# A change to a kernel

A Trainium2 kernel in raw Bass. Each change is traced through the code before it is run; then its result is given, and at the end why.

## The inputs

From the reference program:

~~~python
kernel_name = 'mk_hybrid_d2_jaxref_r4_2a8d07'
~~~

The reference program's inputs, by name, type and shape:

~~~text
L0_attn_a_x: float32 [2, 2048, 256]
L0_attn_a_W_in: float32 [256, 512]
L0_attn_a_W_xproj: float32 [256, 128]
L0_attn_a_W_dt: float32 [64, 256]
L0_attn_a_b_dt: float32 [256]
L0_attn_a_W_out: float32 [256, 256]
L0_attn_a_b_out: float32 [256]
L0_attn_a_W_res: float32 [256, 32]
L0_attn_a_A_log: float32 [16]
L0_attn_b_attn_W: float32 [256, 512]
L0_attn_b_attn_b: float32 [512]
L0_attn_b_freq_W: float32 [512, 64]
L0_attn_b_freq_b: float32 [64]
L0_attn_b_out_W: float32 [128, 256]
L0_attn_b_out_b: float32 [256]
L0_attn_b_proj_W: float32 [256, 256]
L0_attn_b_proj_b: float32 [256]
L0_attn_b_identity: float32 [256]
L0_ffn_slot_init: float32 [64, 256]
L0_ffn_w1: float32 [512, 128]
L0_ffn_b1: float32 [128]
L0_ffn_w2: float32 [128, 64]
L0_ffn_b2: float32 [64]
L0_ffn_tau: float32 [1]
L0_ffn_Wih: float32 [768, 256]
L0_ffn_Whh: float32 [768, 256]
L0_ffn_bih: float32 [768]
L0_ffn_bhh: float32 [768]
L0_ffn_wq: float32 [256, 64]
L0_ffn_bq: float32 [64]
L0_ffn_wk: float32 [256, 64]
L0_ffn_bk: float32 [64]
L0_ffn_wv: float32 [256, 256]
L0_ffn_bv: float32 [256]
L0_ffn_ln_g: float32 [256]
L0_ffn_ln_b: float32 [256]
L0_ffn_wvp: float32 [256, 256]
L0_ffn_bvp: float32 [256]
L0_ffn_wo: float32 [256, 256]
L0_ffn_bo: float32 [256]
L1_attn_a_W_in: float32 [1024, 256]
L1_attn_a_conv_w: float32 [512, 4]
L1_attn_a_conv_b: float32 [512]
L1_attn_a_k_ssm: float32 [512, 1024]
L1_attn_a_D_skip: float32 [512]
L1_attn_a_W_out: float32 [256, 512]
L1_attn_b_Wq: float32 [256, 256]
L1_attn_b_Wk: float32 [256, 256]
L1_attn_b_Wv: float32 [256, 256]
L1_attn_b_Wo: float32 [256, 256]
L1_ffn_W1: float32 [1024, 256]
L1_ffn_b1: float32 [1024]
L1_ffn_W2: float32 [256, 1024]
L1_ffn_b2: float32 [256]
~~~

## The kernel

This version passes the check below. Parts that the changes do not touch are left out, as marked.

~~~python
import numpy as np
from contextlib import ExitStack
import concourse.bass as bass
from concourse import mybir
F32 = mybir.dt.float32
I32 = mybir.dt.int32
ACT = mybir.ActivationFunctionType
ALU = mybir.AluOpType
AX = mybir.AxisListType
P = 128
B, T, D = 2, 2048, 256
NT = B * T // P
# ... lines 13 to 27 left out
    def sb(self, name, shape, dt=F32):
        return self.stack.enter_context(self.nc.sbuf_tensor(f"{self.name}_{name}", shape, dt))
    def ps(self, name, shape):
        return self.stack.enter_context(self.nc.psum_tensor(f"{self.name}_{name}", shape, F32))
    def sem(self, name):
        self.sems.append(self.nc.alloc_semaphore(f"{self.name}_{name}"))
        return self.sems[-1]
# ... lines 35 to 59 left out
def layernorm_phase(nc, env, name, natural=None, measured=False, early=None):
# ... lines 61 to 64 left out
    with Phase(nc, name) as ph:
# ... lines 66 to 77 left out
        with nc.Block() as block:
# ... lines 79 to 84 left out
            def _(dve):
# ... lines 86 to 93 left out
                def normalized(q):
# ... lines 95 to 97 left out
                    for t in quarter(q)[0::2]:
                        nc.vector.tensor_scalar(xn[:, t, :], x[:, t, :], mv[:, t, 0:1], rstd[:, t:t + 1], ALU.subtract, ALU.mult).then_inc(xn_vector, 1)
# ... lines 100 to 106 left out
            def _(act):
                nc.scalar.preload_act_table_set(EXP_LN)
                def roots(q):
                    tiles = slice(q * QT, (q + 1) * QT)
                    act.wait_ge(mv_done, (q + 1) * QT)
                    nc.scalar.activation(lnv[:, tiles], mv[:, tiles, 1], ACT.Ln, bias=env["ln_eps"][:, 0:1]).then_inc(ln_done, 1)
                    act.wait_ge(ln_done, q + 1)
                    nc.scalar.activation(rstd[:, tiles], lnv[:, tiles], ACT.Exp, scale=-0.5).then_inc(rstd_done, 1)
                def normalized(q):
                    act.wait_ge(shift_done, q + 1)
                    for t in quarter(q)[1::2]:
                        nc.scalar.activation(xn[:, t, :], x[:, t, :], ACT.Identity, scale=rstd[:, t:t + 1], bias=shift[:, t:t + 1]).then_inc(xn_scalar, 1)
# ... lines 119 to 143 left out
N, R = 16, 64
E = 4
J = D // E
CS = 32
PAD = 2 * CS
EPS_PHASE = 1e-10
EPS_MAG = 1e-8
LN2 = float(np.log(2.0))
H_START = 0.01
def scan_inputs_phase(nc, env):
    ins, xnT, table, gate = env["ins"], env["xnT"], env["table"], env["gate"]
    TURNS = TB
    DH = P
    TU = T // 4
    with Phase(nc, "prep") as ph:
        w_in = ph.sb("w_in", [P, KD, 2 * D])
        w_xp = ph.sb("w_xp", [P, KD, R + 4 * N])
        w_res = ph.sb("w_res", [P, KD, 2 * N])
        w_rep = ph.sb("w_rep", [P, KD, 6, N, E])
        w_dt = ph.sb("w_dt", [R + 1, D])
# ... lines 164 to 167 left out
        rT = ph.sb("rT", [R + 1, B, P])
# ... lines 169 to 173 left out
        dts = ph.sb("dts", [P, B, E, 2, J])
# ... lines 175 to 192 left out
        with nc.Block() as block:
            @block.sync
            def _(sp):
# ... lines 196 to 198 left out
                sp.dma_start(w_dt[0:R, :], ins["L0_attn_a_W_dt"]).then_inc(loaded, 16)
                sp.dma_start(w_dt[R:R + 1, :], ins["L0_attn_a_b_dt"].rearrange("(o e) -> o e", o=1)).then_inc(loaded, 16)
# ... lines 201 to 211 left out
            def _(pool):
# ... lines 213 to 215 left out
                nc.gpsimd.memset(rT[R:R + 1, :, :], 1.0).then_inc(rep_done, 1)
                pool.wait_ge(rep_done, 1)
                pool.wait_ge(loaded, 16 * 5)
                for k in range(KD):
                    for c in range(2):
                        for q, src in ((c, w_xp[:, k, R + c:R + 2 * N:2]), (2 + c, w_res[:, k, c:2 * N:2]),
                                       (4 + c, w_xp[:, k, R + 2 * N + c:R + 4 * N:2])):
                            nc.gpsimd.tensor_copy(w_rep[:, k, q, :, :], src.unsqueeze(2).to_broadcast([P, N, E])).then_inc(rep_done, 1)
# ... lines 224 to 228 left out
            def _(pe):
# ... lines 230 to 232 left out
                with pe.Fori(0, TURNS) as i:
# ... lines 234 to 247 left out
                    for k in range(KD):
                        last = nc.tensor.matmul(p_r[0:R, 0:B, :], w_xp[:, k, 0:R], xz[:, k, :, :], start=(k == 0), stop=(k == KD - 1))
                    last.then_inc(r_done, 1)
                    pe.wait_ge(tab_copied, i * 2 + 2)
                    for q in range(6):
                        for k in range(KD):
                            for b in range(B):
                                dst = (p_t0[b * N * E:(b + 1) * N * E, q, :] if q < 4 else p_t1[b * N * E:(b + 1) * N * E, q - 4, :])
# ... lines 256 to 264 left out
            def _(act):
# ... lines 266 to 268 left out
                with act.Fori(0, TURNS // 2) as pair:
                    for s in range(2):
# ... lines 271 to 280 left out
                        nc.scalar.activation(rT[0:R, :, :], p_r[0:R, 0:B, :], ACT.Copy).then_inc(r_copied, 1)
# ... lines 282 to 289 left out
                        nc.scalar.activation(e[:, :], absx[:, :], ACT.Exp, scale=-1.0).then_inc(exp_done, 1)
                        act.wait_ge(exp_done, i + 1)
                        nc.scalar.activation(big[:, :], e[:, :], ACT.Ln, bias=env["ones"][:, 0:1]).then_inc(log_done, 1)
                for u in range(T // TU):
                    act.wait_ge(unit_done, 4 * u + 4)
                    nc.scalar.activation(xrs[:, :], xsq[:, :], ACT.Ln, scale=2.0 ** 40).then_inc(root_done, 1)
                    act.wait_ge(root_done, 2 * u + 1)
                    nc.scalar.activation(xrs[:, :], xrs[:, :], ACT.Exp, scale=-0.5, bias=env["unit_bias"][:, 0:1]).then_inc(root_done, 1)
            @block.vector
            def _(dve):
                dve.sem_inc(dts_done, 2)
                with dve.Fori(0, TURNS // 2) as pair:
                    for s in range(2):
# ... lines 303 to 311 left out
                        nc.vector.tensor_scalar(small[:, :], e[:, :], 0.02, None, ALU.is_lt).then_inc(poly_done, 1)
                        dve.wait_ge(poly_done, i * 8 + 5)
                        nc.vector.tensor_tensor(poly[4][:, :], poly[3][:, :], e[:, :], ALU.mult).then_inc(poly_done, 1)
                        dve.wait_ge(poly_done, i * 8 + 6)
                        dve.wait_ge(log_done, i + 1)
                        dve.sem_inc(merged, 1)
                        nc.vector.copy_predicated(big[:, :], small[:, :].bitcast(I32), poly[4][:, :]).then_inc(poly_done, 1)
                        dve.wait_ge(poly_done, i * 8 + 7)
                        dve.wait_ge(stored, i * (16 * B) + 16)
                        nc.vector.scalar_tensor_tensor(
                            dts[:, :, :, 0, :].rearrange("p b e j -> p (b e) j"), p_dt[:, :].rearrange("p (f j) -> p f j", j=J), 0.0,
                            big[:, :].rearrange("p (f j) -> p f j", j=J), ALU.max, ALU.add).then_inc(poly_done, 1)
                        dve.wait_ge(poly_done, i * 8 + 8)
                        dve.wait_ge(silu_done, (i + 1) * 2 + 1)
                        nc.vector.tensor_tensor(
                            dts[:, :, :, 1, :].rearrange("p b e j -> p (b e) j"), dts[:, :, :, 0, :].rearrange("p b e j -> p (b e) j"),
                            xin[:, s, :, :].rearrange("p b (e j) -> p (b e) j", j=J), ALU.mult).then_inc(dts_done, 1)
                dve.wait_ge(tab_copied, 2 * TURNS + 2)
                for u in range(T // TU):
                    xr = [table[:, u * TU:(u + 1) * TU, 2 + c] for c in range(2)]
                    if u:
                        dve.wait_ge(soft_done, 2 * u)
                    nc.vector.tensor_scalar(xr0[:, :], xr[0], EPS_PHASE, None, ALU.add).then_inc(unit_done, 1)
                    nc.vector.tensor_tensor(xsq[:, :], xr[1], xr[1], ALU.mult).then_inc(unit_done, 1)
                    dve.wait_ge(unit_done, 4 * u + 2)
                    nc.vector.tensor_tensor(xrs[:, :], xr0[:, :], xr0[:, :], ALU.mult).then_inc(unit_done, 1)
                    dve.wait_ge(unit_done, 4 * u + 3)
                    nc.vector.tensor_tensor(xsq[:, :], xsq[:, :], xrs[:, :], ALU.add).then_inc(unit_done, 1)
# ... lines 340 to 347 stand in the diff
    ins, table, gate, gated = env["ins"], env["table"], env["gate"], env["xnT"]
    scratch = env["scratch"]
    NCH, CHUNKS = T // CS, 8
    YS, MASKS = CS // 4, 8
    TAB_STEP = 2
    SHIFT = 2.0 ** 10
    FINAL = {who: CS * len(order) for who, (order, _) in STEPS.items()}
    CLEARS = len(STEPS)
    LEAVERS = len(STEPS)
    with Phase(nc, "scan") as ph:
        step_in = ph.sb("step_in", [P, 2, CS, 2, J])
        tab = ph.sb("tab", [P, 2, CS, 6])
        c_masked = ph.sb("c_masked", [P, 2, CS, 2, 8])
        y_mask = ph.sb("y_mask", [P, 8])
        mean_mat = ph.sb("mean_mat", [P, 32])
        eps_row = ph.sb("eps_row", [1, 3])
        h_start = ph.sb("h_start", [P, 2])
        a_neg, a_log, a_pos = ph.sb("a_neg", [P, 1]), ph.sb("a_log", [P, 1]), ph.sb("a_pos", [P, 1])
# ... lines 366 to 384 stand in the diff
        def after(engine, who, name, par, k):
            if k < 0:
                par, k = 1 - par, CS - 1
            engine.wait_ge(counts[par][who], k * len(STEPS[who][0]) + STEPS[who][0].index(name) + 1)
        def before_step_0(engine, who):
            order, first = STEPS[who]
            engine.sem_inc(counts[1][who], FINAL[who] - (len(order) - order.index(first)))
        def leave(engine, k):
            if k == 1:
                engine.sem_inc(left, 1)
        def following(par, k):
            return (par, k + 1) if k < CS - 1 else (1 - par, 0)
        with nc.Block() as block:
            @block.sync
            def _(sp):
                sp.dma_start(y_mask[:, :], ins["c_y_mask"]).then_inc(const, 16)
                sp.dma_start(mean_mat[:, :], ins["c_mean"]).then_inc(const, 16)
                sp.dma_start(h_start[:, :], ins["c_h_start"]).then_inc(const, 16)
                a_src = ins["L0_attn_a_A_log"].unsqueeze(1).to_broadcast([N, E])
                for b in range(B):
                    sp.dma_start(a_log[b * N * E:(b + 1) * N * E, :], a_src).then_inc(const, 16)
                def load(par, t0):
                    for b in range(B):
                        for e in range(E):
                            src = scratch[b, bass.ds(t0, CS), e * 2 * J:(e + 1) * 2 * J].unsqueeze(0).to_broadcast([N, CS, 2 * J])
                            dst = step_in[b * N * E + e:(b + 1) * N * E:E, par, :, :, :].rearrange("p t f j -> p t (f j)")
                            sp.dma_start(dst, src).then_inc(dma_in[par], 16)
                load(0, 0)
                sp.sem_inc(cleared, CLEARS)
                with sp.Fori(0, NCH // CHUNKS) as i:
                    for q in range(CHUNKS):
# ... lines 416 to 422 left out
                        load(1 - par, (n + 1) * CS)
# ... lines 424 to 430 left out
            def _(pe):
                pe.wait_ge(const, 16 * 5)
                pe.wait_ge(start, 3)
                def carrier(par, slot):
                    for q in range(4):
                        rows = slice(32 * q, 32 * q + 32)
                        last = nc.tensor.matmul(p_car[slot][rows, 0:2], mean_mat[rows, :], hs[rows, :], start=False, stop=True)
                    last.then_inc(counts[par]["pe"], 1)
                def epsilon(slot, start=True):
                    nc.tensor.matmul(p_car[slot][:, 0:3], env["ones"][0:1, :], eps_row[:, :], start=start, stop=not start)
                epsilon(1)
                before_step_0(pe, "pe")
                after(pe, "dve", "h1", 1, CS - 1)
                carrier(1, 1)
                after(pe, "pe", "carrier", 1, CS - 1)
                pe.sem_inc(counts[1]["pe"], 1)
                epsilon(0)
                with pe.Fori(0, NCH // CHUNKS) as i:
                    for q in range(CHUNKS):
# ... lines 450 to 452 left out
                        pe.sem_inc(taken, 1)
                        for k in range(CS):
                            slot = k % 2
                            after(pe, "dve", "h1", par, k)
                            carrier(par, slot)
                            epsilon(1 - slot)
                            for half in range(2):
                                for comp in range(2):
                                    last = nc.tensor.matmul(p_y[par][J * half:J * half + J, k * 4:k * 4 + 4],
                                                            hb[:, slot, 2 - comp, :], c_masked[:, par, k, comp, 4 * half:4 * half + 4],
                                                            start=(comp == 0), stop=(comp == 1))
                            last.then_inc(counts[par]["pe"], 1)
                            leave(pe, k)
                epsilon(0, start=False)
            @block.scalar
            def _(act):
                nc.scalar.preload_act_table_set(EXP_LN)
                act.wait_ge(const, 16 * 5)
                act.wait_ge(start, 3)
                nc.scalar.activation(a_pos[:, :], a_log[:, :], ACT.Exp).then_inc(a_ready, 1)
                act.wait_ge(a_ready, 1)
                nc.scalar.activation(a_neg[:, :], a_pos[:, :], ACT.Copy, scale=-1.0).then_inc(a_ready, 1)
                act.wait_ge(a_ready, 2)
                def op(par, dst, src, func, **kw):
                    nc.scalar.activation(dst, src, func, **kw).then_inc(counts[par]["act"], 1)
                def after_state(par, k, slot):
                    after(act, "act", "th2", par, k)
# ... lines 480 to 499 stand in the diff
                    act.wait_ge(tab_in, n + 1)
                    nc.scalar.activation(c_masked[:, par, :, :, m], tab[:, par, :, 4:6], ACT.Copy, scale=y_mask[:, m:m + 1]).then_inc(mask_in, 1)
                copy_table(0, 0)
                for m in range(MASKS):
                    mask_table(0, 0, m)
                act.wait_ge(dma_in[0], DMAS * 16)
                nc.scalar.activation(alpha[:, 0, :], step_in[:, 0, 0, 0, :], ACT.Exp, scale=a_neg[:, 0:1]).then_inc(al_first, 1)
                before_step_0(act, "act")
                act.wait_ge(h_ready, 2)
                after_state(1, CS - 1, 1)
                with act.Fori(0, NCH // CHUNKS) as i:
                    for q in range(CHUNKS):
                        par, n = q % 2, i * CHUNKS + q
                        act.wait_ge(cleared, (n + 1) * CLEARS)
                        act.sem_inc(taken, 1)
                        for k in range(CS):
                            nxt, k_nxt = following(par, k)
                            if k == CS - 1:
                                act.wait_ge(dma_in[nxt], (i * (CHUNKS // 2) + (q + 1) // 2 + 1) * (DMAS * 16))
                            op(par, alpha[:, (k + 1) % 2, :], step_in[:, nxt, k_nxt, 0, :], ACT.Exp, scale=a_neg[:, 0:1])
                            if k == TAB_STEP:
                                copy_table(1 - par, (n + 1) * CS)
                            if TAB_STEP < k <= TAB_STEP + MASKS:
                                mask_table(1 - par, n + 1, k - TAB_STEP - 1)
                            after(act, "dve", "r2", par, k)
                            op(par, lr[:, :], r2[:, :], ACT.Ln, bias=EPS_MAG)
                            after(act, "act", "l", par, k)
                            op(par, M[:, :], lr[:, :], ACT.Exp, scale=0.5)
                            after(act, "dve", "n2", par, k)
                            op(par, ln2[:, :], n2[:, :], ACT.Ln, scale=SHIFT * SHIFT, bias=SHIFT * SHIFT * (EPS_PHASE * EPS_PHASE + 1e-24))
                            after(act, "act", "M", par, k)
                            op(par, E2[:, :], M[:, :], ACT.Exp, scale=-2.0)
                            after(act, "act", "ln2", par, k)
                            op(par, rsq[:, :], ln2[:, :], ACT.Exp, scale=-0.5, bias=float(np.log(2.0 * SHIFT)))
                            after(act, "act", "E", par, k)
                            op(par, L1[:, :], E2[:, :], ACT.Ln, bias=1.0)
                            after(act, "act", "L1", par, k)
                            op(par, R[:, :], L1[:, :], ACT.Exp, scale=-1.0)
                            after(act, "act", "R", par, k)
                            op(par, th2[:, :], R[:, :], ACT.Square, scale=2.0, bias=-1.0)
                            after_state(par, k, k % 2)
                            leave(act, k)
            @block.vector
            def _(dve):
                dve.wait_ge(const, 16 * 5)
                dve.wait_ge(start, 3)
                def tt(sem, out, a, b, op):
                    nc.vector.tensor_tensor(out, a, b, op).then_inc(sem, 1)
                def stt(sem, out, in0, scalar, in1, op0, op1, **kw):
                    nc.vector.scalar_tensor_tensor(out, in0, scalar, in1, op0, op1, **kw).then_inc(sem, 1)
                def b_products(sem, par, k):
                    for comp in range(2):
                        nc.vector.tensor_scalar(bx[:, comp, :], step_in[:, par, k, 1, :], tab[:, par, k, comp:comp + 1], None, ALU.mult).then_inc(sem, 1)
                def after_state(par, k, slot):
                    sem = counts[par]["dve"]
                    nxt, k_nxt = following(par, k)
                    after(dve, "dve", "h0", par, k)
# ... lines 557 to 573 stand in the diff
                    nc.vector.tensor_tensor(
                        gated[:, :, :].rearrange("p h (b t) -> p (h b) t", b=B)[:, :, bass.ds(t0 + t, YS)],
                        p_y[par][:, cols].rearrange("p (t m) -> p m t", m=4),
                        gate[:, :, :, :].rearrange("p h b t -> p (h b) t")[:, :, bass.ds(t0 + t, YS)], ALU.mult).then_inc(y_out, 1)
                dve.wait_ge(dma_in[0], DMAS * 16)
                dve.wait_ge(tab_in, 1)
                b_products(bx_first, 0, 0)
                dve.wait_ge(bx_first, 2)
                before_step_0(dve, "dve")
                sem = counts[1]["dve"]
                nc.vector.tensor_scalar(hs[:, :], h_start[:, :], float(J), None, ALU.mult).then_inc(h_ready, 1)
                nc.vector.tensor_copy(hb[:, 1, 2, :], h_start[:, 0:1].to_broadcast([P, J])).then_inc(sem, 1)
                dve.wait_ge(h_ready, 1)
                nc.vector.tensor_copy(hb[:, 1, 1, :], h_start[:, 1:2].to_broadcast([P, J])).then_inc(sem, 1)
# ... lines 588 to 593 stand in the diff
                        par, n = q % 2, i * CHUNKS + q
                        sem = counts[par]["dve"]
                        dve.wait_ge(cleared, (n + 1) * CLEARS)
                        dve.sem_inc(taken, 1)
# ... lines 598 to 607 stand in the diff
                            for comp in range(2):
                                after(dve, "dve", f"w{comp}", par, k)
                                tt(sem, sq[:, comp, :], w[:, comp, :], w[:, comp, :], ALU.mult)
                            after(dve, "dve", "sq1", par, k)
                            tt(sem, r2[:, :], sq[:, 0, :], sq[:, 1, :], ALU.add)
                            after(dve, "dve", "r2", par, k)
                            stt(sem, n2[:, :], w[:, 0, :], 2 * EPS_PHASE, r2[:, :], ALU.mult, ALU.add)
                            if k == CS - 1:
                                dve.wait_ge(dma_in[nxt], (i * (CHUNKS // 2) + (q + 1) // 2 + 1) * (DMAS * 16))
# ... lines 617 to 622 stand in the diff
                            stt(sem, uw[:, 0, :], w[:, 0, :], EPS_PHASE, rsq[:, :], ALU.add, ALU.mult)
                            tt(sem, uw[:, 1, :], w[:, 1, :], rsq[:, :], ALU.mult)
                            after(dve, "act", "R", par, k)
                            for comp in range(2):
                                after(dve, "dve", f"uw{comp}", par, k)
                                stt(sem, hb[:, slot, 2 - comp, :], R[:, :], 0.5, uw[:, comp, :], ALU.subtract, ALU.mult, accum_out=hs[:, comp:comp + 1])
                            after_state(par, k, slot)
                            leave(dve, k)
                        output(par, n * CS, CS - 1)
def scan_output_phase(nc, env):
    ins, x, gated, stats = env["ins"], env["x"], env["xnT"], env["ln_stats"]
    U, BANKS, BT_ = 2, 8, 8
    with Phase(nc, "yout") as ph:
        w_out = ph.sb("w_out", [P, KD, D])
        b_out = ph.sb("b_out", [P, D])
        p_o = [ph.ps(f"p_o{k}", [P, U, D]) for k in range(BANKS)]
        loaded, biased, o_done, added, measured = (ph.sem(n) for n in ("loaded", "biased", "o_done", "added", "measured"))
        with nc.Block() as block:
            @block.sync
            def _(sp):
                sp.dma_start(w_out[:, :, :], k_tiles(ins["L0_attn_a_W_out"])).then_inc(loaded, 16)
                sp.dma_start(b_out[:, :], rows(ins["L0_attn_a_b_out"])).then_inc(loaded, 16)
            @block.tensor
            def _(pe):
                pe.wait_ge(loaded, 32)
                for u in range(NT // U):
                    if u >= BANKS:
                        pe.wait_ge(added, u - BANKS + 1)
# ... lines 651 to 657 left out
            def _(dve):
                dve.wait_ge(loaded, 32)
                for g in range(NT // BT_):
                    xs = x[:, g * BT_:(g + 1) * BT_, :]
                    nc.vector.tensor_tensor(xs, xs, b_out[:, :].unsqueeze(1).to_broadcast([P, BT_, D]), ALU.add).then_inc(biased, 1)
# ... lines 663 to 682 left out
SLOTS, TOPK = 64, 8
DQ, DH = D // 4, D // 2
# ... lines 685 to 688 left out
        self.sem, self.names = sem, names.split()
    def after(self, engine, name):
        engine.wait_ge(self.sem, self.names.index(name) + 1)
# ... lines 692 to 698 left out
def rows(ap, n=P):
    return row(ap).to_broadcast([n, ap.shape[0]])
def k_tiles(ap):
    return ap.rearrange("(k p) e -> p k e", p=P)
def route_phase(nc, env, name):
# ... lines 704 to 706 left out
    with Phase(nc, name) as ph:
        w1, w2, b1, b2, tau = (env[n] for n in ("route_w1", "route_w2", "route_b1", "route_b2", "route_tau"))
# ... lines 709 to 713 left out
        logits, rest, ex, picked, alpha = (ph.sb(n, [P, NT, SLOTS]) for n in ("logits", "rest", "ex", "picked", "alpha"))
# ... lines 715 to 731 left out
        with nc.Block() as block:
# ... lines 733 to 739 left out
            def _(pe):
# ... lines 741 to 745 left out
                def hidden(g):
                    if g >= 2:
                        pe.wait_ge(gelu_done, g - 1)
                    for k in range(KD):
                        last = nc.tensor.matmul(p_h[g % 2][:, :], w1[:, k, :], xnT[:, k, g * (G * P):(g + 1) * (G * P)], start=(k == 0), stop=(k == KD - 1))
# ... lines 751 to 754 left out
                for k in range(KD):
                    last = nc.tensor.matmul(p_t[1][:, 0:1], w1[:, KD + k, :], slot_mean[:, k:k + 1], start=(k == 0), stop=(k == KD - 1))
# ... lines 757 to 767 left out
                for g in range(GROUPS_R):
# ... lines 769 to 774 left out
                    for t in tiles(g):
                        last = nc.tensor.transpose(p_t[g % 2][0:SLOTS, t % G * P:(t % G + 1) * P], alpha[:, t, :], env["ident"][:, :])
                    last.then_inc(t_done, 1)
                    for t in tiles(g):
                        nc.tensor.matmul(p_s[b][0:SLOTS, 0:D], alpha[:, t, :], xn[:, t, :], start=False, stop=False)
                        nc.tensor.matmul(p_s[b][0:SLOTS, D:D + 1], alpha[:, t, :], env["ones"][:, 0:1], start=False, stop=False)
# ... lines 781 to 783 left out
            def _(act):
# ... lines 785 to 800 left out
                for g in range(GROUPS_R):
                    act.wait_ge(neg_done, g + 1)
                    for t in tiles(g):
                        nc.scalar.activation(ex[:, t, :], logits[:, t, :], ACT.Exp, bias=neg_top[:, t:t + 1]).then_inc(ex_done, 1)
# ... lines 805 to 809 left out
            def _(dve):
# ... lines 811 to 826 left out
                def share(g):
# ... lines 828 to 830 left out
                    nc.vector.tensor_tensor(alpha[:, g * G:(g + 1) * G, :], picked[:, g * G:(g + 1) * G, :],
                                            inv[:, g * G:(g + 1) * G].unsqueeze(2).to_broadcast([P, G, SLOTS]), ALU.mult).then_inc(alpha_done, 1)
# ... lines 833 to 844 left out
def slot_phase(nc, env, name):
# ... lines 846 to 848 left out
    with Phase(nc, name) as ph:
# ... lines 850 to 869 left out
        with nc.Block() as block:
# ... lines 871 to 927 left out
            def _(act):
                act.wait_ge(loaded, 16 * DMAS)
                def op(name, out, in_, func, **kw):
                    chain.before(act, name)
                    nc.scalar.activation(out, in_, func, **kw).then_inc(done, 1)
# ... lines 933 to 941 left out
                op("ex", ex[:, :], sc[:, :], ACT.Exp, bias=mx[:, 0:1], accum_out=tot[:, :])
                op("attnT", attnT[:, :], p_b[:, 0:P], ACT.Copy)
                op("lnv", lnv[:, :], mv[:, 1:2], ACT.Ln, bias=env["ln_eps"][:, 0:1])
                op("rstd", rstd[:, :], lnv[:, :], ACT.Exp, scale=-0.5)
# ... lines 946 to 951 left out
            def _(dve):
                dve.wait_ge(loaded, 16 * DMAS)
                def op(name, build):
                    chain.before(dve, name)
                    build().then_inc(done, 1)
                def tt(name, out, a, b, alu):
                    op(name, lambda: nc.vector.tensor_tensor(out, a, b, alu))
# ... lines 959 to 961 left out
                tt("t1", t1[:, :], p_hn[:, 0:D], rz[:, 0:D], ALU.mult)
                tt("t2", t2[:, :], p_in[:, 0:D], t1[:, :], ALU.add)
                tt("d", t1[:, :], slots[:, :], n_[:, :], ALU.subtract)
                tt("zd", t2[:, :], t1[:, :], rz[:, D:2 * D], ALU.mult)
                tt("s_new", s_new[:, :], n_[:, :], t2[:, :], ALU.add)
# ... lines 967 to 970 left out
                tt("y", y[:, :], p_c[:, 0:D], s_new[:, :], ALU.add)
                op("st", lambda: nc.vector.bn_stats(st[:, :], y[:, :]))
                op("mv", lambda: nc.vector.bn_aggr(mv[:, :], st[:, :]))
                op("yn", lambda: nc.vector.tensor_scalar(yn[:, :], y[:, :], mv[:, 0:1], rstd[:, 0:1], ALU.subtract, ALU.mult))
                tt("yg", yn[:, :], yn[:, :], ln_g[:, :], ALU.mult)
                tt("yb", yn[:, :], yn[:, :], ln_b[:, :], ALU.add)
# ... lines 977 to 1010 left out
def slot_layer(name, measured):
    def phase(nc, env):
        with Phase(nc, name) as ph:
# ... lines 1014 to 1017 left out
            with Phase(nc, name + "_in") as ph_in:
# ... lines 1019 to 1021 left out
                w1, w2 = ph_in.sb("w1", [P, 2 * KD, DH]), ph_in.sb("w2", [DH, SLOTS])
                b1, b2, tau = ph_in.sb("b1", [DH, 1]), ph_in.sb("b2", [1, G, SLOTS]), ph_in.sb("tau", [P, 1])
                env["route_w1"], env["route_w2"], env["route_b1"], env["route_b2"], env["route_tau"] = w1, w2, b1, b2, tau
                def weights(sp, loaded):
# ... lines 1026 to 1028 left out
                    sp.dma_start(w1[:, :, :], k_tiles(ins["L0_ffn_w1"])).then_inc(loaded, 16)
# ... lines 1030 to 1041 left out
LEVELS = (T - 1).bit_length()
# ... lines 1043 to 1045 left out
NG = B * T // GT
# ... lines 1047 to 1050 left out
def mix_start_phase(nc, env):
    ins, xnT, parts, mix, mix_bias = env["ins"], env["xnT"], env["parts"], env["mix"], env["mix_bias"]
    with Phase(nc, "mix0") as ph:
# ... lines 1054 to 1065 left out
        with nc.Block() as block:
            @block.vector
            def _(dve):
                nc.vector.tensor_copy(ob_wide[:, :, :], ob_col[:, :].unsqueeze(2).to_broadcast([P, KD, P])).then_inc(first, 1)
                nc.vector.tensor_tensor(env["freq_bias"][:, :], env["freq_bias"][:, :], half_pi[:, :], ALU.add).then_inc(first, 1)
                chain.before(dve, "bias_p")
                for par in range(2):
                    for b in range(B):
                        nc.vector.tensor_copy(parts[:, par, b, 0:LEAD], lead[:, 0:1].to_broadcast([P, LEAD])).then_inc(filled, 1)
# ... lines 1075 to 1127 left out
def mix_levels_phase(nc, env):
# ... lines 1129 to 1131 left out
    GB = NG // B
    M = LEVELS * NG
    with Phase(nc, "mix") as ph:
# ... lines 1135 to 1152 left out
        with nc.Block() as block:
# ... lines 1154 to 1158 left out
            def _(pe):
# ... lines 1160 to 1180 left out
                for m in range(M):
                    if m + 3 < M:
                        freqs(m + 3)
                    if m + 1 < M:
                        products(m + 1)
                    if m < M - NG:
# ... lines 1187 to 1193 left out
            def _(act):
                def angles(m):
# ... lines 1196 to 1201 left out
                    nc.scalar.activation(in_turns[:, m % 2, :], p_f[m % 2][:, :], ACT.Identity, scale=1.0 / (2.0 * np.pi), bias=turn_bias[:, 0:1]).then_inc(turns_done, 1)
# ... lines 1203 to 1213 left out
                for m in range(M):
                    level, b, i = place(m)
                    if m + 1 < M:
                        sines(m + 1)
                    if m + 3 < M:
                        angles(m + 3)
                    act.wait_ge(inv_done, m + 1)
                    if level < LEVELS - 1:
                        if m >= 2:
                            act.wait_ge(t_done, m - 1)
                        for k in range(GP):
                            nc.scalar.activation(scaled[:, m % 2, k, :], zb[:, m % 2, k, D:W], ACT.Copy, scale=inv[:, m % 2, k:k + 1]).then_inc(scaled_done, 1)
                        act.wait_ge(t_done, m + 1)
                        nc.scalar.activation(parts[:, (level + 1) % 2, b, LEAD + i * GT:LEAD + (i + 1) * GT], p_t[m % 2][:, :], ACT.Copy).then_inc(parts_done, 1)
                    else:
                        for k in range(GP):
                            nc.scalar.activation(q_out[:, (b * GB + i) * GP + k, :], zb[:, m % 2, k, 0:D], ACT.Copy, scale=inv[:, m % 2, k:k + 1]).then_inc(q_done, 1)
            @block.gpsimd
            def _(pool):
                for m in range(M):
# ... lines 1234 to 1238 left out
            def _(dve):
                def round_off(m):
# ... lines 1241 to 1243 left out
                    nc.vector.tensor_scalar(whole[:, m % 2, :], in_turns[:, m % 2, :], ROUND, ROUND, ALU.add, ALU.subtract).then_inc(whole_done, 1)
# ... lines 1245 to 1257 left out
                for m in range(M):
                    s = m % 2
                    for k in range(GP):
                        dve.wait_ge(z_done, m * GP + k + 1)
                        if k == 0 and m >= 2:
                            if m - 2 < M - NG:
                                dve.wait_ge(scaled_done, (m - 1) * GP)
                            else:
                                dve.wait_ge(q_done, (m - 1 - (M - NG)) * GP)
# ... lines 1267 to 1271 left out
                    if m + 2 < M:
# ... lines 1273 to 1275 left out
                    if m + 2 < M:
# ... lines 1277 to 1279 left out
                    if m + 2 < M:
                        reduce_low(m + 2)
def mix_output_phase(nc, env):
    ins, x, xnT, q_out, stats = env["ins"], env["x"], env["xnT"], env["q_out"], env["ln_stats"]
    U = GT // P
    UNITS = NT // U
    with Phase(nc, "mix1") as ph:
# ... lines 1287 to 1295 left out
        with nc.Block() as block:
# ... lines 1297 to 1342 left out
            def _(dve):
                dve.wait_ge(loaded, 16 * (3 + KD))
                def bias(u):
                    xs = x[:, u * U:(u + 1) * U, :]
                    nc.vector.tensor_tensor(xs, xs, b_p[:, :].unsqueeze(1).to_broadcast([P, U, D]), ALU.add).then_inc(biased, 1)
# ... lines 1348 to 1411 left out
def ternary_phase(nc, env, name):
    ins, x, xnT = env["ins"], env["x"], env["xnT"]
    GP = GT // P
    with Phase(nc, name) as ph:
# ... lines 1416 to 1420 left out
        sums, scale, minus = ph.sb("sums", [P, 2]), ph.sb("scale", [P, 2]), ph.sb("minus", [P, 2])
# ... lines 1422 to 1431 left out
        chain = Chain(first, "abs0 abs1 total scale minus below0 q0 below1 q1")
        def columns(n):
            return slice(n * GT, (n + 1) * GT)
        with nc.Block() as block:
# ... lines 1436 to 1501 left out
            def _(dve):
                def op(name, build):
                    chain.before(dve, name)
                    build().then_inc(first, 1)
                def left_x(n):
# ... lines 1507 to 1509 left out
                    nc.vector.tensor_tensor(x_rest[:, :, :], xnT[:, :, columns(n)], x_parts[:, n % 2, 0, :, :], ALU.subtract).then_inc(x_left, 1)
                def low_x(n):
                    dve.wait_ge(x_mid, n + 1)
                    nc.vector.tensor_tensor(x_parts[:, n % 2, 2, :, :], x_rest[:, :, :], x_parts[:, n % 2, 1, :, :], ALU.subtract).then_inc(x_low, 1)
                def low_h(u):
                    dve.wait_ge(h_mid, u + 1)
                    nc.vector.tensor_tensor(h_parts[:, 2, u % FT, :], h_rest[:, u % 2, :], h_parts[:, 1, u % FT, :], ALU.subtract).then_inc(h_low, 1)
# ... lines 1517 to 1525 left out
                op("scale", lambda: nc.vector.tensor_scalar(scale[:, :], p_h[0][:, 0:2], 0.5 / (D * DFF), 0.5 * EPS_TERNARY, ALU.mult, ALU.add))
                op("minus", lambda: nc.vector.tensor_scalar(minus[:, :], scale[:, :], -1.0, None, ALU.mult))
                low_x(0)
                for w in range(2):
                    op(f"below{w}", lambda: nc.vector.tensor_scalar(above[:, :], flat[0][w], minus[:, w:w + 1], None, ALU.is_lt))
                    op(f"q{w}", lambda: nc.vector.scalar_tensor_tensor(flat[1][w], flat[0][w], scale[:, w:w + 1], above[:, :], ALU.is_gt, ALU.subtract))
                for n in range(NG):
                    for f in range(FT):
# ... lines 1534 to 1537 left out
                        nc.vector.tensor_tensor(h_rest[:, u % 2, :], h[:, u % 2, :], h_parts[:, 0, f, :], ALU.subtract).then_inc(h_left, 1)
# ... lines 1539 to 1572 left out
RING = LAGS
# ... lines 1574 to 1576 left out
def long_filter_phase(nc, env):
    ins, spectra, forward = env["ins"], env["filter_spectra"], env["forward"]
    with Phase(nc, "filter") as ph:
# ... lines 1580 to 1584 left out
        with nc.Block() as block:
# ... lines 1586 to 1606 left out
            def _(dve):
                nc.vector.tensor_tensor(taps[0:1, 0, :], taps[0:1, 0, :], skip[:, :], ALU.add).then_inc(skip_added, 1)
                for l in range(LAGS):
                    dve.wait_ge(k_copied, 4 * min(l + 1, KB))
                    for mt in range(2):
                        for c in range(2):
# ... lines 1613 to 1618 left out
                            else:
                                nc.vector.tensor_tensor(dst, k_spec[:, l, mt, c, :], shifted, ALU.subtract if minus else ALU.add).then_inc(summed, 1)
                    dve.wait_ge(summed, 6 * l + 4)
                    nc.vector.tensor_tensor(spectra[:, l, :, 1, :], turned[:, l, :, :], spectra[:, l, :, 0, :], ALU.subtract).then_inc(summed, 1)
                    nc.vector.tensor_tensor(spectra[:, l, :, 2, :], turned[:, l, :, :], spectra[:, l, :, 0, :], ALU.add).then_inc(summed, 1)
def convolution_phase(nc, env):
    ins, x, xnT = env["ins"], env["x"], env["xnT"]
    G, forward, inverse = env["filter_spectra"], env["forward"], env["inverse"]
    UNITS = 2 * B * BLOCKS
    HALO = TAPS - 1
    BANKS = 2 * FORMS * CW // 512
    with Phase(nc, "conv") as ph:
# ... lines 1631 to 1659 left out
        with nc.Block() as block:
# ... lines 1661 to 1726 left out
            def _(act):
# ... lines 1728 to 1730 left out
                for n in range(-2, UNITS + 1):
# ... lines 1732 to 1742 left out
                    if inside(n + 2):
# ... lines 1744 to 1757 left out
                        for ct in range(CU):
                            c = h * CU + ct
                            nc.scalar.activation(u[:, ct, :], xT[:, m % 2, ct, 0:NB], ACT.Identity, scale=conv_w[:, c, 0:1], bias=conv_b[:, c:c + 1]).then_inc(first_done, 1)
                    if inside(n + 1):
                        slot = place(n + 1)[2] % RING
                        if inside(n):
                            held = [lags(n) - 1 - l for l in range(lags(n)) if (place(n)[2] - l) % RING == slot]
# ... lines 1765 to 1767 left out
                        for q in range(BANKS):
                            act.wait_ge(f_done, (n + 1) * BANKS + q + 1)
                            nc.scalar.activation(spec[:, slot, :, :, :].rearrange("p m f c -> p (m f) c")[:, 2 * q:2 * q + 2, :], p_f[q][:, :, :], ACT.Copy).then_inc(f_copied, 1)
            @block.vector
            def _(dve):
# ... lines 1773 to 1784 left out
                for n in range(-1, UNITS):
# ... lines 1786 to 1799 left out
                    if inside(n):
# ... lines 1801 to 1819 left out
                        nc.vector.tensor_tensor(z_spec[:, :, 0, :], total[:, :, 0, :], total[:, :, 2, :], ALU.subtract).then_inc(z_made, 1)
# ... lines 1821 to 1842 left out
HEADS, HD = 16, 16
# ... lines 1844 to 1851 left out
def attention_inputs_phase(nc, env):
    ins, xnT, v, scratch = env["ins"], env["xnT"], env["v"], env["qk_scratch"]
    UNITS = 4
    M, GB = NG * UNITS, NG // B
    SLOTS_W, SLOTS_R, SLOTS_P = 3, 3, 4
    with Phase(nc, "qkv") as ph:
# ... lines 1858 to 1871 left out
        with nc.Block() as block:
            @block.sync
            def _(sp):
                for m in range(M):
# ... lines 1876 to 1879 left out
                for k in range(SLOTS_P):
                    sp.wait_ge(stored[k], M // SLOTS_P * 16)
            @block.tensor
            def _(pe):
# ... lines 1884 to 1894 left out
                for m in range(M):
                    if m + 2 < M:
# ... lines 1897 to 1908 left out
            def _(dve):
                for step in range(M + 3):
                    m = step
                    if m < M:
                        g, b, i, u = place(m)
                        scale = HD ** -0.5 if u < 2 else 1.0
# ... lines 1915 to 1917 left out
                        nc.vector.scalar_tensor_tensor(crossed[:, m % 2, :], p_w[m % SLOTS_W][:, :], scale, sin[:, i * GT:(i + 1) * GT], ALU.mult, ALU.mult).then_inc(crossed_done, 1)
                        if m >= 2:
                            dve.wait_ge(rot_done, m - 1)
                        nc.vector.scalar_tensor_tensor(upright[:, m % 2, :], p_w[m % SLOTS_W][:, :], scale, cos[:, i * GT:(i + 1) * GT], ALU.mult, ALU.mult).then_inc(upright_done, 1)
                    m = step - 2
                    if 0 <= m < M:
# ... lines 1924 to 1927 left out
                        nc.vector.tensor_tensor(rest[:, m % SLOTS_R, :], rot[:, m % SLOTS_R, :], parts[:, m % SLOTS_P, 0, :], ALU.subtract).then_inc(rest_done, 1)
                    m = step - 3
                    if 0 <= m < M:
                        dve.wait_ge(mid_done, m + 1)
                        nc.vector.tensor_tensor(parts[:, m % SLOTS_P, 2, :], rest[:, m % SLOTS_R, :], parts[:, m % SLOTS_P, 1, :], ALU.subtract).then_inc(low_done, 1)
                    m = step - 1
                    if 0 <= m < M:
# ... lines 1935 to 1941 left out
            def _(act):
                for step in range(M + 2):
                    m = step - 1
                    if 0 <= m < M:
# ... lines 1946 to 1950 left out
                    if 0 <= m < M:
                        act.wait_ge(rest_done, m + 1)
                        nc.scalar.activation(parts[:, m % SLOTS_P, 1, :], rest[:, m % SLOTS_R, :], ACT.Copy).then_inc(mid_done, 1)
                    if step < M and step % 2:
# ... lines 1955 to 1957 left out
def attention_phase(nc, env):
# ... lines 1959 to 1961 left out
    UNITS = HG * TB
# ... lines 1963 to 2000 left out
    def slot(it, h):
        return (it * HG + h) % SLOTS_QK
    with Phase(nc, "attn") as ph:
# ... lines 2004 to 2027 left out
        with nc.Block() as block:
            @block.sync
            def _(sp):
                def load(it, h):
                    k, b, first = slot(it, h), it // (GROUPS // B), (it % (GROUPS // B) * HG + h) * HD
# ... lines 2033 to 2036 left out
                def move_rows(it):
                    sp.wait_ge(top_copied, it + 1)
                    for r in range(PARTS):
                        for h0, h1 in row_runs(it):
                            dst = qT[ROWS + r:ROWS + r + 1, slot(it, h0):slot(it, h0) + h1 - h0, :].rearrange("o h t -> o (h t)")
                            sp.dma_start(dst, top_rows[h0 * TB:h1 * TB, r, :]).then_inc(top_in, 16)
# ... lines 2043 to 2079 left out
            def _(pe):
# ... lines 2081 to 2099 left out
                def piece(m, u):
                    h, j, n = PIECES[u]
                    k, width = slot(m, h), piece_width(u)
# ... lines 2103 to 2112 left out
                def scores(it, n, pair):
# ... lines 2114 to 2117 left out
                    for h in (2 * pair, 2 * pair + 1):
                        dst = ps[:, h, :]
                        k = kT[:, slot(it, h), kt * P:(kt + 1) * P]
                        q = qT[:, slot(it, h), c * GT + off:(c + 1) * GT]
# ... lines 2122 to 2172 left out
            def _(act):
# ... lines 2174 to 2177 left out
                nc.scalar.activation(kT[ROWS:ROWS + PARTS, :, :], env["ones"][ROWS:ROWS + PARTS, 0:1].unsqueeze(2).to_broadcast([PARTS, SLOTS_QK, T]), ACT.Copy).then_inc(ones_done, 1)
# ... lines 2179 to 2190 left out
                for it in range(GROUPS):
                    for n, (c, kt) in enumerate(STEPS):
                        off, step = max(kt - GP * c, 0) * P, it * len(STEPS) + n
                        for pair in range(2):
# ... lines 2195 to 2197 left out
                            nc.scalar.activation(pT[(2 * n + pair) % 4][:, :, off:], ps[:, 2 * pair:2 * pair + 2, off:], ACT.Exp).then_inc(exp_done, 1)
# ... lines 2199 to 2204 left out
            def _(dve):
# ... lines 2206 to 2225 left out
                def top_split(m):
# ... lines 2227 to 2231 left out
                    nc.vector.scalar_tensor_tensor(top_rest[:, :], top[:, :], -1.0, top_parts[:, 0, :], ALU.mult, ALU.subtract).then_inc(top_done, 1)
# ... lines 2233 to 2235 left out
                    nc.vector.tensor_tensor(top_parts[:, 2, :], top_rest[:, :], top_parts[:, 1, :], ALU.subtract).then_inc(top_done, 1)
                def divide(chunk):
# ... lines 2238 to 2246 left out
                    nc.vector.tensor_tensor(dst, turned[:, :, :, 0:HD], inv[:, :, :].unsqueeze(3).to_broadcast([P, GP, HG, HD]), ALU.mult).then_inc(top_read, 1)
# ... lines 2248 to 2261 left out
def attention_output_phase(nc, env):
    ins, x, y, stats = env["ins"], env["x"], env["attended"], env["ln_stats"]
    U, SLOTS_T = 2, 3
    with Phase(nc, "attn_out") as ph:
# ... lines 2266 to 2270 left out
        UNITS = NT // U
# ... lines 2272 to 2340 left out
def host_layout(**inputs):
# ... lines 2342 to 2344 left out
    b, n, e = p // (N * E), p // E % N, p % E
    m = np.arange(8)
    arrays["c_y_mask"] = ((e[:, None] % 2 == m // 4) & (e[:, None] // 2 == m // 2 % 2) & (b[:, None] == m % 2)).astype(np.float32)
    arrays["c_mean"] = ((p[:, None] % 32) // E == np.arange(32) // E).astype(np.float32) / np.float32(D)
# ... lines 2349 to 2400 left out
~~~

## The check

Each version is built for the chip and then run in the instruction-level simulator with its race detector on. The run must end, and the outputs must be finite and agree with the reference within bounds. A version can fail by a data race, a semaphore race, a deadlock, NaN or inf, wrong values, a read of memory that it has not written, or a refusal by the build. The simulator fills memory that was never written with NaN and refuses most reads of bytes that still belong to an earlier tile.

## Change 1, to the kernel above

~~~diff
--- before.py
+++ after.py
@@ -340,8 +340,8 @@
                     dve.wait_ge(root_done, 2 * u + 2)
                     nc.vector.tensor_tensor(xr[0], xr0[:, :], xrs[:, :], ALU.mult).then_inc(soft_done, 1)
                     nc.vector.tensor_tensor(xr[1], xr[1], xrs[:, :], ALU.mult).then_inc(soft_done, 1)
-DVE_STEP = ["c0", "c1", "w0", "w1", "sq0", "sq1", "r2", "n2", "bx0", "bx1", "uw0", "uw1", "h0", "h1", "nh", "hp", "dot", "dl", "F", "s", "V"]
-ACT_STEP = ["al", "l", "M", "ln2", "E", "rsq", "L1", "R", "th2", "l2", "mag", "lnh", "nsq", "lm", "lnn", "ru", "rs", "cm"]
+DVE_STEP = ["c0", "c1", "w0", "w1", "sq0", "sq1", "r2", "n2", "bx0", "bx1", "am", "be", "uw0", "uw1", "h0", "h1", "nh", "hp", "dot", "dd", "y2", "y", "V"]
+ACT_STEP = ["al", "l", "M", "ln2", "E", "rsq", "L1", "R", "th2", "l2", "mag", "nsq", "lm", "lnn", "lnh", "rs", "ru", "C"]
 PE_STEP = ["carrier", "y"]
 STEPS = {"dve": (DVE_STEP, "h0"), "act": (ACT_STEP, "l2"), "pe": (PE_STEP, "carrier")}
 def scan_phase(nc, env):
@@ -366,19 +366,21 @@
         alpha = ph.sb("alpha", [P, 2, J])
         hb = ph.sb("hb", [P, 2, 3, J])
         c, w, sq, uw, bx, V = (ph.sb(n, [P, 2, J]) for n in ("c", "w", "sq", "uw", "bx", "V"))
-        r2, n2, rsq, R, th2, nh, lm, dl, mag, ru, F, cm = (
-            ph.sb(n, [P, J]) for n in ("r2", "n2", "rsq", "R", "th2", "nh", "lm", "dl", "mag", "ru", "F", "cm"))
+        r2, n2, rsq, R, th2, nh, lm, mag, ru, C = (
+            ph.sb(n, [P, J]) for n in ("r2", "n2", "rsq", "R", "th2", "nh", "lm", "mag", "ru", "C"))
+        am, be, dd, y2, y = (ph.sb(n, [P, J]) for n in ("am", "be", "dd", "y2", "y"))
         act_ps = [ph.ps(f"act_ps{k}", [P, 512]) for k in range(2)]
         lr, E2, ln2 = (act_ps[0][:, q * J:(q + 1) * J] for q in range(3))
         M, L1, l2, lnh = (act_ps[1][:, q * J:(q + 1) * J] for q in range(4))
         hs, products = ph.sb("hs", [P, 2]), ph.sb("products", [P, 2])
         squares, nsq, lnn = act_ps[1][:, 256:259], act_ps[1][:, 260:261], act_ps[0][:, 260:261]
-        dot, s_, rs = (ph.sb(n, [P, 1]) for n in ("dot", "s", "rs"))
+        dot, rs = (ph.sb(n, [P, 1]) for n in ("dot", "rs"))
         p_car = [ph.ps(f"p_car{k}", [P, 512]) for k in range(2)]
         p_y = [ph.ps(f"p_y{k}", [P, 512]) for k in range(2)]
         const, start, a_ready, h_ready = ph.sem("const"), ph.sem("start"), ph.sem("a_ready"), ph.sem("h_ready")
         dma_in = [ph.sem(f"dma_in{k}") for k in range(2)]
         tab_in, mask_in, bx_first, al_first = ph.sem("tab_in"), ph.sem("mask_in"), ph.sem("bx_first"), ph.sem("al_first")
+        powers_first = ph.sem("powers_first")
         y_out, left, cleared, taken = ph.sem("y_out"), ph.sem("left"), ph.sem("cleared"), ph.sem("taken")
         counts = [{who: ph.sem(f"{who}_steps{par}") for who in STEPS} for par in range(2)]
         DMAS = B * E
@@ -480,20 +482,20 @@
                     op(par, l2[:, :], th2[:, :], ACT.Ln, bias=EPS_MAG)
                     after(act, "act", "l2", par, k)
                     op(par, mag[:, :], l2[:, :], ACT.Exp, scale=0.5)
-                    after(act, "dve", "nh", par, k)
-                    op(par, lnh[:, :], nh[:, :], ACT.Ln)
                     after(act, "pe", "carrier", par, k)
                     op(par, squares[:, :], p_car[slot][:, 0:3], ACT.Square, accum_out=nsq[:, :])
                     after(act, "act", "mag", par, k)
                     op(par, lm[:, :], mag[:, :], ACT.Ln, bias=EPS_MAG)
                     after(act, "act", "nsq", par, k)
                     op(par, lnn[:, :], nsq[:, :], ACT.Ln)
+                    after(act, "dve", "nh", par, k)
+                    op(par, lnh[:, :], nh[:, :], ACT.Ln)
+                    after(act, "act", "lnn", par, k)
+                    op(par, rs[:, :], lnn[:, :], ACT.Exp, scale=-0.5)
                     after(act, "act", "lnh", par, k)
                     op(par, ru[:, :], lnh[:, :], ACT.Exp, scale=-0.5)
-                    after(act, "act", "lnn", par, k)
-                    op(par, rs[:, :], lnn[:, :], ACT.Exp, scale=-0.5)
-                    after(act, "dve", "s", par, k)
-                    op(par, cm[:, :], dl[:, :], ACT.Exp, scale=s_[:, 0:1])
+                    after(act, "dve", "y", par, k)
+                    op(par, C[:, :], y[:, :], ACT.Exp)
                 def copy_table(par, t0):
                     nc.scalar.activation(tab[:, par, :, :], table[:, bass.ds(t0, CS), :], ACT.Copy).then_inc(tab_in, 1)
                 def mask_table(par, n, m):
@@ -557,17 +559,20 @@
                     after(dve, "act", "th2", par, k)
                     stt(sem, nh[:, :], hb[:, slot, 2, :], 2 * EPS_PHASE, th2[:, :], ALU.mult, ALU.add)
                     nc.vector.tensor_scalar(hb[:, slot, 0, :], hb[:, slot, 2, :], EPS_PHASE, None, ALU.add).then_inc(sem, 1)
-                    after(dve, "act", "nsq", par, k)
+                    after(dve, "pe", "carrier", par, k)
                     stt(sem, products[:, :], p_car[slot][:, 0:2], 1.0, tab[:, nxt, k_nxt, 2:4], ALU.mult, ALU.mult, accum_out=dot[:, :])
                     after(dve, "act", "lm", par, k)
-                    stt(sem, dl[:, :], alpha[:, (k + 1) % 2, :], 1.0, lm[:, :], ALU.subtract, ALU.mult)
+                    after(dve, "dve", "dot", par, k)
+                    stt(sem, dd[:, :], lm[:, :], dot[:, 0:1], am[:, :], ALU.mult, ALU.mult)
+                    tt(sem, y2[:, :], lm[:, :], be[:, :], ALU.mult)
+                    after(dve, "act", "rs", par, k)
+                    after(dve, "dve", "y2", par, k)
+                    stt(sem, y[:, :], dd[:, :], rs[:, 0:1], y2[:, :], ALU.mult, ALU.add)
                     after(dve, "act", "ru", par, k)
-                    stt(sem, F[:, :], mag[:, :], EPS_MAG, ru[:, :], ALU.add, ALU.mult)
-                    after(dve, "act", "rs", par, k)
-                    after(dve, "dve", "dot", par, k)
-                    nc.vector.tensor_scalar(s_[:, :], rs[:, :], dot[:, 0:1], -0.25, ALU.mult, ALU.add).then_inc(sem, 1)
-                    after(dve, "dve", "F", par, k)
-                    tt(sem, V[:, :, :], hb[:, slot, 0:2, :], F[:, :].unsqueeze(1).to_broadcast([P, 2, J]), ALU.mult)
+                    tt(sem, V[:, :, :], hb[:, slot, 0:2, :], ru[:, :].unsqueeze(1).to_broadcast([P, 2, J]), ALU.mult)
+                def powers(sem, k):
+                    nc.vector.tensor_scalar(am[:, :], alpha[:, (k + 1) % 2, :], 1.0, None, ALU.subtract).then_inc(sem, 1)
+                    nc.vector.tensor_scalar(be[:, :], alpha[:, (k + 1) % 2, :], -0.25, 1.25, ALU.mult, ALU.add).then_inc(sem, 1)
                 def output(par, t0, k):
                     t, cols = k + 1 - YS, slice(4 * (k + 1 - YS), 4 * (k + 1))
                     after(dve, "pe", "y", par, k)
@@ -588,6 +593,8 @@
                 nc.vector.memset(th2[:, :], H_START ** 2).then_inc(h_ready, 1)
                 dve.wait_ge(h_ready, 2)
                 dve.wait_ge(al_first, 1)
+                powers(powers_first, CS - 1)
+                dve.wait_ge(powers_first, 2)
                 after_state(1, CS - 1, 1)
                 with dve.Fori(0, NCH // CHUNKS) as i:
                     for q in range(CHUNKS):
@@ -598,10 +605,10 @@
                         for k in range(CS):
                             slot = k % 2
                             nxt, k_nxt = following(par, k)
-                            after(dve, "act", "cm", par, k - 1)
+                            after(dve, "act", "C", par, k - 1)
                             after(dve, "dve", "V", par, k - 1)
                             for comp in range(2):
-                                tt(sem, c[:, comp, :], V[:, comp, :], cm[:, :], ALU.mult)
+                                tt(sem, c[:, comp, :], V[:, comp, :], C[:, :], ALU.mult)
                             for comp in range(2):
                                 after(dve, "dve", f"c{comp}", par, k)
                                 tt(sem, w[:, comp, :], c[:, comp, :], bx[:, comp, :], ALU.add)
@@ -617,6 +624,8 @@
                                 dve.wait_ge(tab_in, n + 2)
                                 dve.sem_inc(taken, 1)
                             b_products(sem, nxt, k_nxt)
+                            after(dve, "act", "al", par, k)
+                            powers(sem, k)
                             if k and k % YS == 0:
                                 output(par, n * CS, k - 1)
                             after(dve, "act", "rsq", par, k)
~~~

### Trace

1. The hunks, in order.
- Step lists: `DVE_STEP` gains "am", "be", "dd", "y2", "y" and loses "dl", "F", "s" (21 to 23 names). `ACT_STEP` is reordered, with "cm" renamed "C" (18 names).
- Buffers: `dl`, `F`, `cm`, `s_` are removed; SBUF tiles `C`, `am`, `be`, `dd`, `y2`, `y` ([P, 64]) and semaphore `powers_first` are added. PSUM allocation is unchanged.
- ScalarE `after_state`: "lnh" (`act_ps[1]`) moves behind "lnn", "rs" goes ahead of "ru", and `C = Exp(y)` waits on dve "y".
- VectorE `after_state`: the read of `p_car[slot][:, 0:2]` now waits on pe "carrier" instead of act "nsq". New ops are `dd`, `y2`, `y`; `V` uses `ru`; the helper `powers` is new.
- Prologue: `powers(powers_first, CS - 1)` and a wait for 2.
- Loop head: the wait moves from "cm" to "C", and `c = V * C`.
- Loop body: a wait on act "al", then `powers(sem, k)` after `b_products`.

2. Do the lists match the issued increments? VectorE issues c0, c1, w0, w1, sq0, sq1, r2, n2, bx0, bx1, am, be, uw0, uw1, h0, h1, nh, hp, dot, dd, y2, y, V. That is 23, in list order. ScalarE issues al, l, M, ln2, E, rsq, L1, R, th2, l2, mag, nsq, lm, lnn, lnh, rs, ru, C, which is 18 in list order. For `before_step_0` on dve, `FINAL` = 32·23 = 736 and "h0" has index 14, so the preset is 736 − 9 = 727. Two copies into `hb` and seven ops of `after_state` bring it to 736. On act, `FINAL` = 576 and "l2" has index 9, so the preset is 567 and nine ops follow. The counts agree. The prologue `powers` counts on its own semaphore and leaves the 727 undisturbed.

3. Arithmetic. Before: `s = rs·dot − 0.25`, `cm = exp((α−1)·lm·s)`, and `c = hb·(mag+EPS_MAG)·ru·cm`. After: `y = lm·dot·(α−1)·rs + lm·(1.25 − 0.25α)`. Since 1.25 − 0.25α = 1 − 0.25(α−1), `y = (α−1)·lm·(rs·dot − 0.25) + lm`. With `lm = Ln(mag + EPS_MAG)`, `exp(lm)` supplies the dropped factor. The two forms agree up to rounding and table error.

4. First reads of new names. In the prologue, `dve.wait_ge(al_first, 1)` covers `alpha[:, 0, :]`, and (31+1) % 2 = 0 is the slot `powers` reads. `dve.wait_ge(powers_first, 2)` precedes the reads of `am` and `be`. In the loop at k = 0, act "al" writes `alpha[:, 1, :]` and `after(dve, "act", "al", par, k)` waits for act count 1 before `powers` reads it. `C` is first read after act count 31·18+17+1 = 576, its own increment. Every new name is written before it is read.

5. `am` and `be` on one engine. The wait on dve "h0" (count 23k+15) and the wait on "dot" (23k+19) lie between the write of `am` (23k+11) and its read in `dd`. These counts include am and be, so that read is closed. The next overwrite follows `after(dve, "dve", "V", par, k - 1)`, which covers `dd` and `y2`. `y` reads `dd` and `y2` behind the wait on "y2" (23k+21). `y` is rewritten in step k+1 only after the wait on "C" of step k. `V` reads `hb[:, slot, 0:2, :]`, written by hp and h1, both under the wait on "dot"; dropping the "F" wait therefore loses nothing.

6. `alpha` reuse. ScalarE rewrites slot 1 at k = 2, after its wait on dve "y" of step 1 (count 23+22 = 45), far above am and be of step 0 (11, 12). Closed.

7. Operands. `dd` takes `lm`, `am` and pointer scalar `dot` from SBUF, all from partition 0. `y` is built likewise. The `products` op keeps one PSUM tensor input. These forms raise no refusal, and the added SBUF is under 2 KiB per partition.

8. Deadlock? The chain in step k runs: dve h1 → pe carrier → act nsq → lm → dve dd; dve nh (needs only h0, th2) → act lnh; act lnn → rs → dve y → act C. `ru` is issued before the wait on "y", so dve V is reachable. "al" is the first act op of the step and needs no dve op of that step. At k = 31 it waits on `dma_in[nxt]`, which VectorE has already waited on itself at that point. The chain has no cycle.

9. The moved wait on `p_car`. Two engines read this tensor:
- ScalarE: `after(act, "pe", "carrier", par, k)`, then `op(par, squares[:, :], p_car[slot][:, 0:3], ACT.Square, accum_out=nsq[:, :])`.
- VectorE: `after(dve, "pe", "carrier", par, k)`, then `stt(sem, products[:, :], p_car[slot][:, 0:2], ...)`.

`p_car[k]` is [P, 512] fp32, one 2 KiB bank, and both reads cover all 128 partitions. Does anything else order them? In the prologue (par 1, k 31, slot 1) the pe preset is 64 − 2 = 62 and `carrier(1, 1)` gives 63. Both engines wait for 31·2+1 = 63. VectorE's earlier act wait is "th2", 31·18+9 = 567, met by the preset alone. ScalarE has no dve wait in `after_state` before the Square, now that "nh" has moved behind it; `h_ready` precedes both reads. At k = 0, both wait for pe count 1 and VectorE's latest act wait is "th2" (9), below "nsq" (12). At k = 15 the values are pe 31 and act 279 against 282. At k = 31 they are pe 63 and act 567 against 570. The next act wait on VectorE, "lm", comes after the read. The Trainium skill, "PSUM — Partial Sum Buffer", states that two different engines on one bank and quadrant at once raise `PSUM_COLLISION`, a ScalarE read with a VectorE read included, and that colliding readers get wrong data. The old wait on "nsq" serialized the pair, and the one increment now releases both readers. This is a bank conflict on every step.

10. PE rewriting `p_car`. `epsilon(1 - slot)` in step k+1 clears the bank read in step k. It is issued after the wait on dve "h1" of k+1, which follows "C" and "V" of step k and so both reads. The moved "lnh" touches `act_ps[1]`, whose printed users are all ScalarE ops, with "ru" behind its wait.

11. Weighing. Counts, first reads, arithmetic and wait chains hold. The one fault is step 9: the ScalarE and VectorE reads of `p_car[slot]` have no ordering under any schedule, and it is met first in the prologue on `p_car[1]`. The forecast is a data race reported as a PSUM bank conflict.

Verdict before the run: it fails with a data race (chance of passing: 10 in 100).

### Result

The version failed with a data race.

~~~text
PsumBankConflict: PSUM bank conflict (core 0): DVE READ(scan_p_car1) and the earlier Activation READ(scan_p_car1) both use PSUM bank 3, partitions 0-31, and nothing orders them: the earlier instruction is Activation instruction #207 and engine DVE is only synchronized with Activation instructions through #204.
Prior Instruction I-4012 : ACT Activation wait:S[scan_pe_steps1]>=63 out=[dt.float32@scan_act_ps1_set+256:[[512, 128], [1, 3]], dt.float32@scan_act_ps1_set+260:[[512, 128], [1, 1]]] in=[dt.float32@scan_p_car1_set:[[512, 128], [1, 3]], 0, 1, 0] func=ActivationFunctionType.Square  update:S[scan_act_steps1]++1
Current Instruction I-13307 : DVE TensorScalarPtr wait:S[scan_pe_steps1]>=63 out=[dt.float32@scan_products_set:[[2, 128], [1, 2]], dt.float32@scan_dot_set:[[1, 128], [1, 1]]] in=[dt.float32@scan_p_car1_set:[[512, 128], [1, 2]], 1, dt.float32@scan_tab_set+2:[[384, 128], [1, 2]]] op0=AluOpType.mult reverse0=False op1=AluOpType.mult reverse1=False apply_transpose=False is_tensor_scalar_addr=False is_scalar_tensor_tensor=True is_tensor_tensor_scan=False negate_second_output=False  update:S[scan_dve_steps1]++1
~~~

## Trying a fix

Step 9 found it: the DVE `products` read of `scan_p_car1` and the ACT Square (#207) both wait only for `scan_pe_steps1` >= 63, DVE being synchronized through #204. One reader must wait for the other; "nsq" serves, since it follows the carrier and needs no later VectorE op.

~~~diff
--- before.py
+++ after.py
@@ -560,5 +560,5 @@
                     stt(sem, nh[:, :], hb[:, slot, 2, :], 2 * EPS_PHASE, th2[:, :], ALU.mult, ALU.add)
                     nc.vector.tensor_scalar(hb[:, slot, 0, :], hb[:, slot, 2, :], EPS_PHASE, None, ALU.add).then_inc(sem, 1)
-                    after(dve, "pe", "carrier", par, k)
+                    after(dve, "act", "nsq", par, k)
                     stt(sem, products[:, :], p_car[slot][:, 0:2], 1.0, tab[:, nxt, k_nxt, 2:4], ALU.mult, ALU.mult, accum_out=dot[:, :])
                     after(dve, "act", "lm", par, k)
~~~

In the prologue VectorE now waits for act count 31·18 + 12 = 570, which the Square itself supplies, so the reads of `p_car[slot]` follow one another, and the carrier wait is inherited. No count or buffer changes. The Square needs only the carrier, so no cycle arises. What remains is a fault hidden behind the first, such as the new waits around `am`, `be` and `y`; their orders hold when recounted, so a pass is likely. Chance of passing: 92 in 100.

The patched version passed the check.

The run confirms that ordering the two reads lets the check pass; it was a simulator run, and the patched version was not run on a chip. The patch cures the fault: "nsq" is the Square's own increment, so VectorE reads `p_car[slot]` only after it. The overlap of `products` with the Square is given up, and with it one line of the change. The printed lines show a second place where the pair could be ordered: the Square could instead wait for dve "dot", which after the change needs the carrier and no act op later than "th2". That order was not run.

## Why change 1 failed

The deciding rule is the one in the Trainium skill, "PSUM — Partial Sum Buffer": two engines on one bank and quadrant at once raise `PSUM_COLLISION`, read against read included. A chip would be harmed wherever the reads overlap, with status 1004 and mostly wrong data for the readers (not run). Both reads stand in the original kernel, where `after(dve, "act", "nsq", par, k)` protected them.

The trace in hindsight. Step 9 decided it: it named the two reads and the wait value that they share, and step 11 named the prologue as first meeting, all of which fit the message. Its counts recount correctly (567, 9 against 12, 279 against 282, 567 against 570). Step 8 rested partly on left-out lines: the `after_state` calls and the VectorE prologue are printed, but parts of the PE and SP loops are not. The patched version keeps the arithmetic, `powers` and both step lists, so its pass supports steps 2 to 7 in the simulator. The trace named no second fault, and the run showed none.

To carry over. When a wait ahead of a PSUM read is moved from another reader's semaphore to the producer's, list every engine that accesses that bank and quadrant and check that some chain of waits on completion still orders the accesses of different engines, since two engines there at once collide, even when both only read.
